# A change to a kernel

A Trainium2 kernel in raw Bass. Each change is traced through the code before it is run; then its result is given, and at the end why.

## The inputs

From the reference program:

~~~python
kernel_name = 'mk_gnn_resnorm_d1_gnn_r32_e8a216'
_drawn_inputs = setup_inputs
def setup_inputs(seed: int=0):
    np.random.seed(seed)
    _w = jnp.asarray
    def _rec_inputs():
        import jax
        import jax.numpy as jnp
        _gk = jax.random.key(seed)
        x = -0.0005121 + 1.001 * jax.random.normal(jax.random.fold_in(_gk, 1), (3125, 64), jnp.float32)
        _s = jax.random.randint(jax.random.fold_in(_gk, 2), (25000,), 0, 3125, jnp.int32)
        _d = jax.random.randint(jax.random.fold_in(_gk, 3), (25000,), 0, 3125, jnp.int32)
        _loop = jnp.arange(3125, dtype=jnp.int32)
        src = jnp.concatenate([_s, _d, _loop])
        dst = jnp.concatenate([_d, _s, _loop])
        _o = jnp.argsort(dst, stable=True)
        src = src[_o]
        dst = dst[_o]
        edge_weight1 = jax.random.uniform(jax.random.fold_in(_gk, 12), (53125, 1), jnp.float32, 0.0, 0.999999)
        return (x, src, dst, edge_weight1)
    x, src, dst, edge_weight1 = _rec_inputs()
    def _L0_gnn_setup():
        import jax, jax.numpy as jnp
        import numpy as np
        N_NODES = 50000
        N_EDGES = 25000
        NODE_NF = 64
        HIDDEN_NF = 128
        def _linear_params(key, fan_in, fan_out):
            kw, kb = jax.random.split(key)
            bound = 1.0 / np.sqrt(fan_in)
            W = jax.random.uniform(kw, (fan_in, fan_out), minval=-bound, maxval=bound, dtype=jnp.float32)
            b = jax.random.uniform(kb, (fan_out,), minval=-bound, maxval=bound, dtype=jnp.float32)
            return (W, b)
        key = jax.random.key(seed)
        ks = jax.random.split(key, 8)
        h = jax.random.normal(ks[0], (N_NODES, NODE_NF), dtype=jnp.float32)
        row = jax.random.randint(ks[1], (N_EDGES,), 0, N_NODES)
        col = jax.random.randint(ks[2], (N_EDGES,), 0, N_NODES)
        dist = jax.random.uniform(ks[3], (N_EDGES, 1), dtype=jnp.float32)
        eW1, eb1 = _linear_params(ks[4], 2 * NODE_NF + 1, HIDDEN_NF)
        eW2, eb2 = _linear_params(ks[5], HIDDEN_NF, HIDDEN_NF)
        nW1, nb1 = _linear_params(ks[6], HIDDEN_NF + NODE_NF, HIDDEN_NF)
        nW2, nb2 = _linear_params(ks[7], HIDDEN_NF, NODE_NF)
        return {'h': h, 'row': row, 'col': col, 'dist': dist, 'eW1': eW1, 'eb1': eb1, 'eW2': eW2, 'eb2': eb2, 'nW1': nW1, 'nb1': nb1, 'nW2': nW2, 'nb2': nb2}
    _L0_gnn_all = _L0_gnn_setup()
    _L0_gnn_in = {k: v for k, v in _L0_gnn_all.items() if k in ('eW1', 'eb1', 'eW2', 'eb2', 'nW1', 'nb1', 'nW2', 'nb2')}
    del _L0_gnn_all
    return {'x': x, 'src': src, 'dst': dst, 'edge_weight1': edge_weight1, 'L0_gnn_eW1': _L0_gnn_in['eW1'], 'L0_gnn_eb1': _L0_gnn_in['eb1'], 'L0_gnn_eW2': _L0_gnn_in['eW2'], 'L0_gnn_eb2': _L0_gnn_in['eb2'], 'L0_gnn_nW1': _L0_gnn_in['nW1'], 'L0_gnn_nb1': _L0_gnn_in['nb1'], 'L0_gnn_nW2': _L0_gnn_in['nW2'], 'L0_gnn_nb2': _L0_gnn_in['nb2']}
def setup_inputs(seed=0):
    import zlib
    import numpy as np
    out = dict(_drawn_inputs(seed))
    spreads = {}
    factors = {'edge_weight1': 39.441, 'L0_gnn_nb1': 4.257}
    for name, (base, spread) in spreads.items():
        noise = np.random.default_rng([zlib.crc32(name.encode()), seed]).standard_normal(out[name].shape)
        drawn = base * np.exp(spread * noise) if base else spread * noise
        out[name] = jnp.asarray(drawn.astype(out[name].dtype))
    for name, factor in factors.items():
        out[name] = (out[name] * factor).astype(out[name].dtype)
    return out
~~~

## The kernel

This version passes the check below. Parts that the changes do not touch are left out, as marked.

~~~python
from contextlib import ExitStack
import concourse.bass as bass
from concourse import mybir
F32 = mybir.dt.float32
BF16 = mybir.dt.bfloat16
I32 = mybir.dt.int32
ALU = mybir.AluOpType
ACT = mybir.ActivationFunctionType
AX = mybir.AxisListType
ENG = mybir.EngineType
NODES, NF, HID = 3125, 64, 128
EDGES = 53125
LO = 125
WIN = NODES // LO
EP = 125
ECOL = EDGES // EP
SLOT = 128
GT = 4
SPLITS = 3
EPS = 1e-5
ROUND = 1.5 * 2.0 ** 23
LOAD = [50, 30, 40, 46, 52, 52, 52, 52, 51]
CHUNKS = len(LOAD)
COL0 = [sum(LOAD[:k]) for k in range(CHUNKS)]
EVEN = [n + n % 2 for n in LOAD]
LEFT = WIN * (SLOT - 1)
# ... lines 27 to 29 left out
FULL = [full_tiles(k) for k in range(CHUNKS)]
COLS = [n + WIN for n in FULL]
SURE = [-(-(EP * sum(LOAD[:k + 1]) - LEFT) // SLOT) for k in range(CHUNKS)]
FLUSH = EDGES // SLOT
TILES = FLUSH + WIN
GROUPS = TILES // GT
TABLE = 512
CMAX, NMAX, BATCH = max(COLS), max(EVEN), 6
V = 4
# ... lines 39 to 45 stand in the diff
assert all(EP * COL0[k] // SLOT + FULL[k] <= TABLE for k in range(CHUNKS)) and EP * max(LOAD) + SLOT <= 8000
def chunk_of(g):
    for k in range(CHUNKS):
        if GT * (g + 1) <= SURE[k]:
            return k
    return CHUNKS - 1
def laid(k):
# ... lines 53 to 113 stand in the diff
        at(VECTOR, 85 + 2 * i, (RESIDUAL, 0, i))
    for s in list(VECTOR):
        for name, k, i in VECTOR[s]:
            if name == READ:
                at(TENSOR, s + 1, (LAY, k, 0))
# ... lines 119 to 130 stand in the diff
PAIR_SPANS = [(a, min(a + 4, len(PAIRS))) for a in range(0, len(PAIRS), 4)]
PARTS = [(s, b, min(b + 4, WIN)) for s in range(1, SPLITS) for b in range(0, WIN, 4)]
# ... lines 133 to 135 left out
def part_use(s, b1):
    if s == 0:
        return USE_PQ + (b1 + 1) // 2 - 1
    return USE_PARTS + PARTS.index((s, (b1 - 1) // 4 * 4, b1))
# ... lines 140 to 144 left out
def build(nc, x, src, dst, edge_weight, eW1, eb1, eW2, eb2, nW1, nb1, nW2, nb2, out):
    with ExitStack() as ctx:
        def sb(name, shape, dt=F32):
            return ctx.enter_context(nc.sbuf_tensor(name, shape, dt))
        def ps(name, shape, dt=F32):
            return ctx.enter_context(nc.psum_tensor(name, shape, dt))
# ... lines 151 to 166 left out
        ident_b = sb("ident_b", [128, 128], BF16)
        minus_b = sb("minus_b", [128, 128], BF16)
        pick_b = sb("pick_b", [SPLITS, SPLITS * SPLITS], BF16)
        before = sb("before", [128, 128])
        ones = sb("ones", [128, 128])
# ... lines 172 to 175 left out
        bw_in = sb("bw_in", [1, 2, HID])
        bw_part = sb("bw_part", [SPLITS, 2, SPLITS, HID], BF16)
        b2_rows = sb("b2_rows", [SPLITS, GT, HID], BF16)
# ... lines 179 to 209 left out
        dest_row = sb("dest_row", [1, V, WIN])
        dest_t = sb("dest_t", [1, 2, WIN])
        dest_col = sb("dest_col", [V * WIN, 1])
        upto_col = sb("upto_col", [WIN, 1])
        ge = sb("ge", [WIN, CMAX])
        queue_f = sb("queue_f", [1, CHUNKS + 1])
        queue_i = sb("queue_i", [1, CHUNKS + 1], I32)
# ... lines 217 to 225 stand in the diff
        lay = sb("lay", [128, 1 + SPLITS, CMAX], BF16)
        layT = sb("layT", [CMAX, 1 + SPLITS, SLOT], BF16)
        q_index = sb("q_index", [128, TABLE], I32)
        p_at = sb("p_at", [1, TABLE], I32)
# ... lines 230 to 243 stand in the diff
        squared = sb("squared", [LO, GT, NF])
# ... lines 245 to 254 stand in the diff
        upto_ps = [t[0:WIN, 66:67] for t in flat_ps]
# ... lines 256 to 263 stand in the diff
                 "v_done ident_ready consts_ready agg_clear work_ready work_read wc_in "
                 "b2_ps_ready b2_copied q_stored enc_ready load_ready "
                 "totals_ready offsets_ready dest_ready dests_ready upto_ready window_ready window_read rest_ready restT_ps_ready restT_ready "
                 "to_ready hots_ready sort_mm sorted_ready index_ready sort_read w_split w_parted "
                 "hot_ready layT_ps_ready layT_ready hotT_ready hot32_ready step_ready pre_ready h1_ready e_ready e2_ready seg_ready "
                 "agg_added agg_whole hx_ps_ready hx_ready x_centred hid_ps_ready hid_summed hid_ready y_ready y_read ln_var ln_squares ln_sd ln_done out_stored").split()
        (src_in, src_rest_in, dst_in, w_landed, x_in, w1_in, b2_in_sem, w2_in, nodes_in, iotas_ready, fills_ready, zeros_ready,
# ... lines 271 to 273 left out
         to_ready, hots_ready, sort_mm, sorted_ready, index_ready, sort_read, w_split, w_parted,
         hot_ready, layT_ps_ready, layT_ready, hotT_ready, hot32_ready, step_ready, pre_ready, h1_ready, e_ready, e2_ready, seg_ready,
         agg_added, agg_whole, hx_ps_ready, hx_ready, x_centred, hid_ps_ready, hid_summed, hid_ready, y_ready, y_read, ln_var, ln_squares, ln_sd, ln_done, out_stored) = (
# ... lines 277 to 279 left out
        slots_in = [sem(f"slots_in{i}") for i in range(AHEAD)]
        HOTS = 1 + V
        FILLS = 7
# ... lines 283 to 291 stand in the diff
            return flat[:, at].rearrange("p (t e) -> p t e", e=width)
        def windows_of(t, n):
# ... lines 294 to 297 left out
        def _(sp):
            def load_nodes(c0, c1, landed):
                for a, b in ROWS:
                    sp.dma_start(src_i[a:b, c0:c1], src.rearrange("(p t) -> p t", p=EP)[a:b, c0:c1]).then_inc(landed, 16)
# ... lines 302 to 308 left out
            sp.dma_start(bw_in[:, 0, :], eb2.rearrange("(a f) -> a f", a=1)).then_inc(b2_in_sem, 16)
            sp.dma_start(bw_in[:, 1, :], eW1[2 * NF:2 * NF + 1, :]).then_inc(b2_in_sem, 16)
# ... lines 311 to 313 left out
            sp.dma_start(n1a_sb[:], nW1[NF:NF + HID, :]).then_inc(nodes_in, 16)
            sp.dma_start(nb1_sb[:], nb1.rearrange("(f a) -> f a", a=1)).then_inc(nodes_in, 16)
            sp.dma_start(n2_sb[:], nW2).then_inc(nodes_in, 16)
            sp.dma_start(nb2_sb[:], nb2.rearrange("(a f) -> a f", a=1).to_broadcast([LO, NF])).then_inc(nodes_in, 16)
# ... lines 318 to 323 left out
            sp.wait_ge(b2_copied, SPLITS)
# ... lines 325 to 328 left out
            def store_slots(k):
                n = FULL[k]
                sp.wait_ge(layT_ready, k + 1)
# ... lines 332 to 335 left out
                sp.dma_start(by_tile[where], layT[0:n]).then_inc(lay_stored[k % 2], 16)
                sp.wait_ge(lay_stored[k % 2], 16 * (k // 2 + 1))
                if k == CHUNKS - 1:
                    sp.dma_start(by_tile[FLUSH:TILES], layT[n:n + WIN]).then_inc(lay_stored[1 - k % 2], 16)
                    sp.wait_ge(lay_stored[1 - k % 2], 16 * ((k - 1) // 2 + 2))
            for g in range(GROUPS):
                if g == 0 or chunk_of(g) != chunk_of(g - 1):
                    store_slots(chunk_of(g))
                if g >= AHEAD:
                    sp.wait_ge(*first_done(g - AHEAD))
                    sp.wait_ge(hotT_ready, g - AHEAD + 1)
                slots = slot_table[:, GT * g:GT * g + GT, :].rearrange("v t s -> v (t s)")
                sp.dma_start(lo_wide[:, g % AHEAD, :], slots[0:1].to_broadcast([128, GT * SLOT])).then_inc(slots_in[g % AHEAD], 16)
                sp.dma_start(hotT[LO:128, g % AHEAD, :], slots[1:1 + SPLITS]).then_inc(slots_in[g % AHEAD], 16)
# ... lines 350 to 356 left out
        def _(act):
            A = nc.scalar
# ... lines 359 to 363 left out
            def clear(t):
                A.activation(t[:], ones[:, 0:1].to_broadcast([HID, NODES]), ACT.Copy, scale=0.0).then_inc(agg_clear, 1)
# ... lines 366 to 371 left out
            def load_twice(v, a, b):
                t = w_in if v == 0 else enc_i[:, v - 1, :]
                A.activation(load[:, a:b, v, :], twice(high(t, a, b)), ACT.Copy).then_inc(load_ready, 1)
# ... lines 375 to 378 left out
            def split_weights(k):
# ... lines 380 to 384 left out
                A.activation(lay[:, 1, 0:c], bank[:, 0, 0:c], ACT.Copy)
                if k < CHUNKS - 1:
                    A.activation(rest[:], bank[:, :, n:n + WIN], ACT.Copy).then_inc(rest_ready, 1)
                act.wait_ge(w_split, k + 1)
                A.activation(lay[:, 0, 0:c], lo_i[:, 0:c], ACT.Copy)
                A.activation(lay[:, 2:4, 0:c], w_rest[:, 1:3, 0:c], ACT.Copy).then_inc(w_parted, 1)
            def turn_lay(k):
# ... lines 392 to 401 stand in the diff
                A.activation(xT[0:r, q0:q1, :],
                             work_ps[n % 4][0:r, 0:(q1 - q0) * LO].rearrange("p (b l) -> p b l", b=q1 - q0),
                             ACT.Copy).then_inc(work_read, 1)
            for q, (b0, b1) in enumerate(PAIRS):
                n = b1 - b0
                act.wait_ge(work_ready, USE_PQ + q + 1)
                both = work_ps[(USE_PQ + q) % 4][0:LO, 0:2 * n * HID].rearrange("p (q b f) -> p q b f", q=2, b=n)
                A.activation(p_table[0:LO, b0:b1, 0, :], both[:, 0], ACT.Copy)
                A.activation(q_sb[:, b0:b1, :], both[:, 1], ACT.Copy).then_inc(work_read, 1)
# ... lines 411 to 415 left out
            def copy_part(i):
                s, b0, b1 = PARTS[i]
                act.wait_ge(work_ready, USE_PARTS + i + 1)
                A.activation(p_table[0:LO, b0:b1, s, :],
                             work_ps[(USE_PARTS + i) % 4][0:LO, 0:(b1 - b0) * HID].rearrange("p (b f) -> p b f", b=b1 - b0),
                             ACT.Copy).then_inc(work_read, 1)
            for s in range(SPLITS):
# ... lines 423 to 432 stand in the diff
                copy_part(i)
                if i == 7:
                    split_weights(0)
                    turn_lay(0)
                if i == 9:
                    load_coded(1)
# ... lines 439 to 447 stand in the diff
                    act.wait_ge(*second_done(m - 2))
                A.activation(h1[:, m % 2, :], pre_ps[m % 2][:], ACT.Silu, bias=eb1_sb[:, 0:1]).then_inc(h1_ready, 1)
            def silu2(m):
                act.wait_ge(*second_done(m))
                if m >= 2:
                    act.wait_ge(*seg_done(m - 2))
                A.activation(e2[:, m % 2, :], e_ps[m % 2][:], ACT.Silu).then_inc(e2_ready, 1)
            def node_x(n):
# ... lines 456 to 458 left out
                A.activation(hx[:, b0 * LO:b1 * LO], hid_banks[n][:, 0:(b1 - b0) * LO], ACT.Copy).then_inc(hx_ready, 1)
# ... lines 460 to 473 left out
            def squares(i):
                act.wait_ge(y_read, i + 1)
                for b in range(*OUT_SPANS[i]):
                    summed = sum(OUT_SPANS[j][1] - OUT_SPANS[j][0] for j in ACT_SQUARES if j < i) + b - OUT_SPANS[i][0]
                    act.wait_ge(ln_var, summed)
                    A.activation(square[:], yc[:, b, :], ACT.Square, accum_out=stat[:, 1, b:b + 1]).then_inc(ln_var, 1)
            def deviation(i):
# ... lines 481 to 483 left out
                A.activation(stat[:, 2, b0:b1], stat[:, 1, b0:b1], ACT.Sqrt, bias=eps_sb[:, 0:1],
                             scale=1.0 / NF).then_inc(ln_sd, 1)
            for m in range(GROUPS):
                if m > TIGHT:
                    silu2(m - 1)
# ... lines 489 to 498 stand in the diff
                    elif name == LAY:
                        turn_lay(k)
                if m in CODED_STEP:
                    load_coded(CODED_STEP[m])
                for name, n, i in TENSOR.get(m, ()):
                    if name == NODE_X:
                        node_x(n)
                n = m - FLUSH_GROUP - 3
                if n == 1:
# ... lines 508 to 513 stand in the diff
            hidden(5)
            squares(1)
# ... lines 516 to 522 left out
        def _(pool):
# ... lines 524 to 526 left out
            P.iota(dest_i[:], pattern=[[128, V], [1, WIN]], base=0, channel_multiplier=0).then_inc(iotas_ready, 1)
# ... lines 528 to 553 left out
        def _(pe):
            def mm(o, lhsT, rhs, start, stop, **kw):
                return nc.tensor.matmul(o, lhsT, rhs, start=start, stop=stop, **kw)
            def sort(k, i):
                c, n = COLS[k], BAT0[k] + i
                a, m = batches(k)[i]
                if i == 0:
# ... lines 561 to 573 stand in the diff
                    pe.wait_ge(dest_ready, k + 1)
                    mm(upto_ps[k % 2], tiles_upto[0:1, :], ones[0:1, 0:1], True, True)
                    mm(dest_ps[k % 2], dest_row[:].rearrange("p v b -> p (v b)"), ones[0:1, 0:1], True, True).then_inc(dests_ready, 1)
                elif name == WINDOW:
                    pe.wait_ge(upto_ready, k + 1)
                    mm(window_ps[k % 2][:, 0:FULL[k]], ones[0:WIN - 1, 0:1], ge[0:WIN - 1, 0:FULL[k]], True, True) \
                        .then_inc(window_ready, 1)
                elif name == SORT:
                    sort(k, i)
                elif name == LAY:
                    pe.wait_ge(w_parted, k + 1)
# ... lines 585 to 596 stand in the diff
                    mm(sort_ps[k % 2][:, :, 0:COLS[k]], restT[:], dest_hot[:, :, 0:COLS[k]], False, True) \
                        .then_inc(sorted_ready, 1)
                elif name == NODE_X:
                    node_x(k)
            pe.wait_ge(x_in, 32)
            pe.wait_ge(ident_ready, 1)
            for n, (q0, q1) in enumerate(PAIR_SPANS):
                for q in range(q0, q1):
                    b0, b1 = PAIRS[q]
                    last = nc.tensor.transpose(work_ps[n % 4][0:(b1 - b0) * NF, (q - q0) * LO:(q - q0 + 1) * LO],
                                               x_sb[:, b0 * NF:b1 * NF], ident_f[0:LO, 0:LO])
                last.then_inc(work_ready, 1)
# ... lines 609 to 621 left out
            def p_part(i):
# ... lines 623 to 630 left out
                for t in range(s):
                    last = mm(o, minus_b[0:LO, 0:LO], p_table[0:LO, b0:b1, t, :], False, t == s - 1)
                last.then_inc(work_ready, 1)
# ... lines 634 to 637 left out
            part(WINDOW, 0, 0)
            pe.wait_ge(b2_in_sem, 32)
            for s in range(SPLITS):
# ... lines 641 to 654 stand in the diff
                sort(0, i)
                if i in (1, 3, 5, 7):
                    p_parts(1)
            p_flat = p_table[:].rearrange("p b s f -> p (b s f)")
            def first_layer(m):
                if m == 0 or chunk_of(m) != chunk_of(m - 1):
                    pe.wait_ge(w_split, chunk_of(m) + 1)
                windows = nc.values_load_multi_w_load_instructions(
                    p_at[0:1, GT * m:GT * m + GT], engines=(ENG.PE,), min_val=0, max_val=(WIN - 1) * SPLITS * HID,
                    skip_runtime_bounds_check_because="a window's number is a count of 24 comparisons")[1]
                pe.wait_ge(rows_in[m % RING], 16 * GT * (m // RING + 1))
                pe.wait_ge(hotT_ready, m + 1)
                pe.wait_ge(slots_in[m % AHEAD], 32 * (m // AHEAD + 1))
                if m >= 2:
                    pe.wait_ge(h1_ready, m - 1)
                for j in range(GT):
                    o = pre_ps[m % 2][:, j * 128:(j + 1) * 128]
                    mm(o, q_rows[:, m % RING, j, :], ident_f[:], True, False, is_transpose=True)
                    for s in range(SPLITS):
                        last = mm(o, p_flat[:, bass.ds(windows[j] + s * HID, HID)],
                                  hotT[:, m % AHEAD, j * 128:(j + 1) * 128], False, s == SPLITS - 1)
                return last
            def second_layer(m):
                pe.wait_ge(h1_ready, m + 1)
                if m >= 2:
                    pe.wait_ge(e2_ready, m - 1)
                mm(e_ps[m % 2][:], ones3[:], b2_rows[:].rearrange("p j f -> p (j f)"), True, False)
                for j in range(GT):
                    last = mm(e_ps[m % 2][:, j * HID:(j + 1) * HID], h1[:, m % 2, j * 128:(j + 1) * 128], w2_sb[:],
                              False, j == GT - 1)
                return last
# ... lines 686 to 696 stand in the diff
                out = windows_of(hid_banks[n], n)
                firsts = [b0 + (b0 + e) % 2 for e in range(2) if b0 + (b0 + e) % 2 < b1]
                for first in firsts:
                    q0, q1 = first // 2, (b1 - 1 - first) // 2 + first // 2 + 1
                    last = mm(out[:, first - b0:b1 - b0:2, :], n1x_sb[:, first % 2, :], xT[:, q0:q1, :],
                              first == firsts[0], stop and first == firsts[-1])
                return last
            def node_x(n):
                pe.wait_ge(w_parted, CHUNKS)
                pe.wait_ge(nodes_in, 96)
                pe.wait_ge(zeros_ready, 5)
                if n >= 2:
                    pe.wait_ge(hx_ready, n - 1)
                x_part(n, True).then_inc(hx_ps_ready, 1)
            def hidden(n):
# ... lines 712 to 714 left out
                elif n < 6:
                    pe.wait_ge(hid_summed, n - 1)
                pe.wait_ge(agg_whole, n + 1)
                pe.wait_ge(agg_added, GT * (FLUSH_GROUP + n + 1))
                mm(hid_banks[n][:, 0:(b1 - b0) * LO], n1a_sb[:], agg[0][:, b0 * LO:b1 * LO], n < 6, True) \
                    .then_inc(hid_ps_ready, 1)
            def node_out(i):
# ... lines 722 to 728 left out
                for b in range(b0, b1):
                    at = b - SPANS[n][0]
                    h = hT_first[:] if at < 0 else hT[:, n % 4, at * LO:(at + 1) * LO]
                    last = mm(y_banks[i][0:LO, (b - b0) * NF:(b - b0 + 1) * NF], h, n2_sb[:], True, True)
                last.then_inc(y_ready, 1)
# ... lines 734 to 738 left out
            part(DEST, 1, 0)
            p_parts(1)
            part(WINDOW, 1, 0)
# ... lines 742 to 744 left out
            pe.wait_ge(b2_copied, SPLITS + 1)
            pe.wait_ge(w2_in, 32)
            for m in range(GROUPS):
# ... lines 748 to 767 stand in the diff
                    hidden(0)
                if n >= 1:
                    hidden(n)
                if m == GROUPS - 2:
                    node_out(0)
            segment(GROUPS - 1).then_inc(seg_ready, 1)
# ... lines 774 to 780 left out
        def _(dve):
            D = nc.vector
            steps = [0]
# ... lines 784 to 807 left out
            def nodes(a, b):
                then(D.tensor_copy(node_f[:, a:b], src_i[:, a:b]))
                then(D.tensor_scalar(lo_t[:, a:b], node_f[:, a:b], 1.0 / WIN, -(WIN // 2) / WIN, ALU.mult, ALU.add))
                then(D.tensor_scalar(lo_f[:, a:b], lo_t[:, a:b], ROUND, -ROUND, ALU.add, ALU.add))
                then(D.scalar_tensor_tensor(win_b[:, a:b], lo_f[:, a:b], -float(WIN), node_f[:, a:b], ALU.mult, ALU.add))
# ... lines 813 to 821 left out
            def part(name, k, i):
# ... lines 823 to 825 left out
                n, m, c0 = LOAD[k], EVEN[k], COL0[k]
# ... lines 827 to 839 left out
                elif name == TOTAL:
                    done(scanned[k, 2])
                    mark(D.tensor_copy(run_end[:], count3[:, :, m - 1]))
                    for a, b in WSPLIT:
                        last = mark(D.tensor_copy(run_prev[:, a + 1:b], count3[:, a:b - 1, m - 1]))
# ... lines 845 to 901 left out
                elif name == WINDOW:
# ... lines 903 to 905 left out
                    mark(D.tensor_scalar(p_at[0:1, where], window_ps[k % 2][:, 0:FULL[k]], float(SPLITS * HID), None, ALU.mult))
# ... lines 907 to 909 left out
                    if k == CHUNKS - 1:
                        mark(D.tensor_scalar(p_at[0:1, FLUSH:TILES], iota_f[0:1, 0:WIN], float(SPLITS * HID), None, ALU.mult))
                        then(D.tensor_scalar(agg_at[0:1, FLUSH:TILES], iota_f[0:1, 0:WIN], float(LO), None, ALU.mult))
                elif name == SORT:
# ... lines 914 to 921 stand in the diff
                if i == 0:
                    dve.wait_ge(nodes_in, 96)
                    then(D.tensor_tensor(yc, yc, nb2_sb[:].unsqueeze(1).to_broadcast(wide), ALU.add))
                    then(D.tensor_reduce(n2_sum[:], n2_sb[:], AX.X, ALU.add))
                    then(D.scalar_tensor_tensor(n2_sb[:], n2_sum[:].to_broadcast([HID, NF]), -1.0 / NF, n2_sb[:], ALU.mult, ALU.add))
                elif i == 1:
                    mark(D.tensor_reduce(stat[:, 3, 0:HALF], yc[:, 0:HALF, :], AX.X, ALU.add))
                elif i == 2:
# ... lines 930 to 934 left out
            def queue(k):
                if k and k not in starts:
                    starts[k] = nc.values_load_multi_w_load_instructions(
                        queue_i[0:1, k:k + 1], engines=(ENG.DVE,), min_val=0, max_val=EP * COL0[k] // SLOT,
                        skip_runtime_bounds_check_because="no more full tiles than edges / 128")[1][0]
                return starts.get(k, 0)
            def pairs(ap):
                return ap.rearrange("p v (a b) -> p v a b", b=2)
# ... lines 943 to 954 stand in the diff
                    return iota0_b[0:EP, 0:width].rearrange("p (a b) -> p a b", b=2).unsqueeze(1) \
                        .to_broadcast([EP, m, width // 2, 2])
                def each(t, width):
                    return t.unsqueeze(2).to_broadcast([EP, m, width // 2, 2])
                made = mark(D.tensor_tensor(pairs(col_hot[:, q, 0:m, 0:c]), iota(c), each(col2[:, a:a + m, :], c), ALU.is_equal))
                D.tensor_tensor(pairs(row_hot[:, q, 0:m, :]), iota(SLOT), each(row2[:, a:a + m, :], SLOT),
                                ALU.is_equal).then_inc(hots_ready, 1)
                done(made)
                for v in range(V):
                    D.tensor_tensor(pairs(load_hot[:, q, 0:m, v, 0:c]), pairs(col_hot[:, q, 0:m, 0:c]),
                                    each(load[:, c0:c0 + m, v, :], c), ALU.mult).then_inc(hots_ready, 1)
            def read_sorted(k):
# ... lines 967 to 974 left out
                if k == 0:
                    dve.wait_ge(sort_mm, len(batches(0)))
                else:
                    dve.wait_ge(sorted_ready, k)
                    dve.wait_ge(w_parted, k)
# ... lines 980 to 1002 left out
            def one_hots(g):
                if g >= 3:
                    dve.wait_ge(hot32_ready, g - 2)
                D.tensor_tensor(pairs(hot[:, g % 3]),
                                iota1_b[:].rearrange("p (a b) -> p a b", b=2)[:, 0:63].unsqueeze(1).to_broadcast([128, GT, 63, 2]),
                                lo2[:, GT * g:GT * g + GT, :].unsqueeze(2).to_broadcast([128, GT, 63, 2]),
                                ALU.is_equal).then_inc(hot_ready, 1)
            def one_hots_turned(g):
                dve.wait_ge(slots_in[g % AHEAD], 32 * (g // AHEAD + 1))
                D.tensor_scalar(hotT[0:LO, g % AHEAD, :], lo_wide[0:LO, g % AHEAD, :], next_p[0:LO, 0:1], None,
                                ALU.is_equal).then_inc(hotT_ready, 1)
            def add_segments(m):
                if m <= FLUSH_GROUP:
                    windows = nc.values_load_multi_w_load_instructions(
                        agg_at[0:1, GT * m:GT * m + GT], engines=(ENG.DVE,), min_val=0, max_val=(WIN - 1) * LO,
                        skip_runtime_bounds_check_because="a window's number is a count of 24 comparisons")[1]
                    dve.wait_ge(*seg_done(m))
                    for j in range(GT):
# ... lines 1021 to 1033 stand in the diff
                o = agg[0][:, b0 * LO:b1 * LO]
                D.tensor_tensor(o, o, agg[1][:, b0 * LO:b1 * LO], ALU.add).then_inc(agg_whole, 1)
# ... lines 1036 to 1044 left out
            def add_out(i):
# ... lines 1046 to 1050 left out
                D.tensor_tensor(yc[:, b0:b1, :], yc[:, b0:b1, :],
                                y_banks[i][0:LO, 0:w * NF].rearrange("p (b f) -> p b f", b=w), ALU.add).then_inc(y_read, 1)
# ... lines 1053 to 1058 left out
            def scale(i):
# ... lines 1060 to 1062 left out
                D.tensor_tensor(yc[:, b0:b1, :], yc[:, b0:b1, :],
                                stat[:, 0, b0:b1].unsqueeze(2).to_broadcast([LO, b1 - b0, NF]), ALU.mult).then_inc(ln_done, 1)
            dve.wait_ge(fills_ready, FILLS)
            dve.wait_ge(src_in, 32)
            nodes(*CODED[0])
            for name, i in ((MATCH, 0), (SCAN, 0), (SCAN, 1), (TOTAL, 0)):
                part(name, 0, i)
            dve.wait_ge(w_landed, 32)
            dve.wait_ge(dst_in, 32)
            encode(*CODED[0])
            for name, i in ((OFFSET, 0), (SUM, 0), (SUM, 1), (DEST, 0), (SLOTS, 0), (SORT, 0), (SORT, 1), (WINDOW, 0)):
                part(name, 0, i)
# ... lines 1075 to 1098 stand in the diff
                if n == 0:
                    merge(0)
# ... lines 1101 to 1135 left out
~~~

## The check

Each version is built for the chip and then run in the instruction-level simulator with its race detector on. The run must end, and the outputs must be finite and agree with the reference within bounds. A version can fail by a data race, a semaphore race, a deadlock, NaN or inf, wrong values, a read of memory that it has not written, or a refusal by the build. The simulator fills memory that was never written with NaN and refuses most reads of bytes that still belong to an earlier tile.

## Change 1, to the kernel above

~~~diff
--- before.py
+++ after.py
@@ -39,7 +39,9 @@
 HALF = WIN // 2 + 1
 WSPLIT = [(0, HALF), (HALF, WIN)]
 RING = 6
-AHEAD = 4
+AHEAD = 6
+HOTS32 = 5
+SORTS = 3
 ENC = 8192
 TAG = 1 << 29
 assert sum(LOAD) == ECOL and TILES % GT == 0 and all(n % 2 == 0 for n in LOAD[:-1]) and V * CMAX <= 512
@@ -53,61 +55,64 @@
     return COLS[k] if k == CHUNKS - 1 else FULL[k]
 def batches(k):
     return [(a, min(BATCH, LOAD[k] - a)) for a in range(0, LOAD[k], BATCH)]
-MATCH, SCAN, TOTAL, OFFSET, SUM, SLOTS, DEST, WINDOW, SORT, READ, CARRY, CLOSE, ENCODE, NODE_X, RESIDUAL, LAY = (
+MATCH, SCAN, TOTAL, OFFSET, SUM, SLOTS, DEST, WINDOW, SORT, READ, CARRY, CLOSE, ENCODE, NODES_OF, NODE_X, RESIDUAL, LAY = (
     "match", "scan", "total", "offset", "sum", "slots", "dest", "window", "sort", "read", "carry", "close", "encode",
-    "node_x", "residual", "lay")
+    "nodes_of", "node_x", "residual", "lay")
 VECTOR, TENSOR = {}, {}
 def at(table, step, *parts):
     table.setdefault(step, []).extend(parts)
-def sorts(k, *steps):
-    for i, s in enumerate(steps):
-        at(VECTOR, s, (SORT, k, i))
-        at(TENSOR, s, (SORT, k, i))
-    assert len(steps) == len(batches(k))
+def sorts(k, hots, steps):
+    for i, (v, t) in enumerate(zip(hots, steps)):
+        at(VECTOR, v, (SORT, k, i))
+        at(TENSOR, t, (SORT, k, i))
+    assert len(hots) == len(steps) == len(batches(k))
 def plan():
     at(TENSOR, 0, (CARRY, 1, 0))
-    sorts(1, 0, 0, 1, 1, 1)
+    sorts(1, [0, 0, 0, 1, 1], [0, 0, 0, 1, 1])
     at(TENSOR, 1, (CLOSE, 1, 0))
-    at(VECTOR, 2, (READ, 1, 0), (ENCODE, 2, 0), (MATCH, 2, 0), (SCAN, 2, 0), (SCAN, 2, 1), (TOTAL, 2, 0))
-    at(TENSOR, 2, (OFFSET, 2, 0))
-    at(VECTOR, 3, (OFFSET, 2, 0), (SUM, 2, 0), (SUM, 2, 1))
-    at(TENSOR, 3, (DEST, 2, 0))
-    at(VECTOR, 4, (DEST, 2, 0), (SLOTS, 2, 0))
-    at(TENSOR, 4, (WINDOW, 2, 0))
-    at(TENSOR, 5, (CARRY, 2, 0))
-    sorts(2, 4, 4, 5, 5, 6, 6, 6)
-    at(VECTOR, 4, (WINDOW, 2, 0))
-    at(TENSOR, 6, (CLOSE, 2, 0))
-    at(VECTOR, 7, (READ, 2, 0), (ENCODE, 3, 0), (MATCH, 3, 0), (SCAN, 3, 0), (SCAN, 3, 1), (TOTAL, 3, 0))
-    at(TENSOR, 7, (OFFSET, 3, 0))
-    at(VECTOR, 8, (OFFSET, 3, 0), (SUM, 3, 0), (SUM, 3, 1))
-    at(TENSOR, 8, (DEST, 3, 0))
-    at(VECTOR, 9, (DEST, 3, 0), (SLOTS, 3, 0), (ENCODE, 4, 0))
-    at(TENSOR, 9, (WINDOW, 3, 0))
-    at(TENSOR, 10, (CARRY, 3, 0))
-    sorts(3, 10, 10, 11, 11, 12, 12, 13, 13)
-    at(VECTOR, 10, (WINDOW, 3, 0))
-    at(TENSOR, 13, (CLOSE, 3, 0))
-    at(VECTOR, 14, (READ, 3, 0))
+    at(VECTOR, 1, (NODES_OF, 2, 0))
+    at(VECTOR, 2, (READ, 1, 0), (MATCH, 2, 0), (SCAN, 2, 0))
+    at(VECTOR, 3, (SCAN, 2, 1), (TOTAL, 2, 0))
+    at(TENSOR, 3, (OFFSET, 2, 0))
+    at(VECTOR, 4, (OFFSET, 2, 0), (SUM, 2, 0), (ENCODE, 2, 0))
+    at(TENSOR, 4, (DEST, 2, 0))
+    at(VECTOR, 5, (SUM, 2, 1), (DEST, 2, 0), (SLOTS, 2, 0))
+    at(TENSOR, 5, (WINDOW, 2, 0))
+    at(TENSOR, 6, (CARRY, 2, 0))
+    at(VECTOR, 6, (WINDOW, 2, 0))
+    sorts(2, [5, 6, 6, 7, 7, 8, 8], [6, 6, 7, 7, 8, 8, 8])
+    at(TENSOR, 8, (CLOSE, 2, 0))
+    at(VECTOR, 7, (NODES_OF, 3, 0))
+    at(VECTOR, 9, (READ, 2, 0), (MATCH, 3, 0), (SCAN, 3, 0))
+    at(VECTOR, 10, (SCAN, 3, 1), (TOTAL, 3, 0), (ENCODE, 3, 0))
+    at(TENSOR, 10, (OFFSET, 3, 0))
+    at(VECTOR, 11, (OFFSET, 3, 0), (SUM, 3, 0))
+    at(TENSOR, 11, (DEST, 3, 0))
+    at(VECTOR, 12, (DEST, 3, 0), (SUM, 3, 1))
+    at(TENSOR, 12, (WINDOW, 3, 0))
+    at(VECTOR, 13, (WINDOW, 3, 0), (SLOTS, 3, 0), (NODES_OF, 4, 0))
+    at(TENSOR, 13, (CARRY, 3, 0))
+    sorts(3, [13, 14, 14, 15, 16, 16, 17, 18], [14, 15, 15, 16, 17, 17, 18, 18])
+    at(TENSOR, 18, (CLOSE, 3, 0))
+    at(VECTOR, 16, (ENCODE, 4, 0))
+    at(VECTOR, 19, (READ, 3, 0))
     for k in range(4, CHUNKS):
-        a = 15 + 12 * (k - 4)
-        at(VECTOR, a - 2, (MATCH, k, 0))
-        at(VECTOR, a - 1, (SCAN, k, 0))
-        at(VECTOR, a, (SCAN, k, 1), (TOTAL, k, 0))
-        at(TENSOR, a, (OFFSET, k, 0))
-        at(VECTOR, a + 2, (OFFSET, k, 0))
-        at(TENSOR, a + 2, (DEST, k, 0))
-        at(VECTOR, a + 3, (SUM, k, 0))
-        at(VECTOR, a + 4, (DEST, k, 0))
-        at(TENSOR, a + 4, (WINDOW, k, 0))
-        at(VECTOR, a + 5, (SUM, k, 1))
-        at(TENSOR, a + 6, (CARRY, k, 0))
-        at(VECTOR, a + 6, (WINDOW, k, 0), (SLOTS, k, 0))
-        steps = [21, 21, 22, 23, 23, 24, 25, 25, 26] if k == 4 else list(range(a + 6, a + 6 + len(batches(k))))
-        sorts(k, *steps)
-        last = steps[-1]
-        at(TENSOR, last, (CLOSE, k, 0))
-        at(VECTOR, last + 2, (READ, k, 0))
+        r = SURE[k - 1] // GT - 4
+        at(VECTOR, r - 17, (MATCH, k, 0))
+        at(VECTOR, r - 16, (SCAN, k, 0))
+        at(VECTOR, r - 15, (SCAN, k, 1), (TOTAL, k, 0))
+        at(TENSOR, r - 14, (OFFSET, k, 0))
+        at(VECTOR, r - 13, (OFFSET, k, 0))
+        at(VECTOR, r - 12, (SUM, k, 0))
+        at(TENSOR, r - 12, (DEST, k, 0))
+        at(VECTOR, r - 11, (DEST, k, 0), (SUM, k, 1))
+        at(VECTOR, r - 10, (SLOTS, k, 0))
+        at(TENSOR, r - 10, (WINDOW, k, 0))
+        at(VECTOR, r - 9, (WINDOW, k, 0))
+        at(TENSOR, r - 7, (CARRY, k, 0))
+        sorts(k, range(r - 10, r - 1), range(r - 9, r))
+        at(TENSOR, r - 1, (CLOSE, k, 0))
+        at(VECTOR, r, (READ, k, 0))
     for n in range(6):
         at(TENSOR, 84 + 2 * n, (NODE_X, n, 0))
     for i in range(4):
@@ -119,12 +124,10 @@
 plan()
 assert all((READ, k, 0) in sum((VECTOR.get(s, []) for s in range(SURE[k - 1] // GT - 3)), []) for k in range(1, CHUNKS))
 CODED = {0: (0, COL0[1]), 1: (COL0[1], COL0[2]), 2: (COL0[2], COL0[3]), 3: (COL0[3], COL0[4]), 4: (COL0[4], ECOL)}
-CODED_STEP = {3: 2, 8: 3, 10: 4}
-SORT_STEP = [-1] * len(batches(0)) + [s for s in sorted(TENSOR) for name, k, i in TENSOR[s] if name == SORT]
-SIGNALLED = [n for n, s in enumerate(SORT_STEP) if s < 2 or SORT_STEP[n + 2:n + 3] == [s]]
+CODED_STEP = {5: 2, 11: 3, 17: 4}
 BAT0 = [sum(len(batches(j)) for j in range(k)) for k in range(CHUNKS)]
 FLUSH_GROUP = FLUSH // GT
-TIGHT = FLUSH_GROUP
+TIGHT = FLUSH_GROUP - 4
 SPANS = [(max(0, GT * n - FLUSH % GT), GT * n + GT - FLUSH % GT) for n in range(TILES // GT - FLUSH_GROUP)]
 assert SPANS[-1][1] == WIN
 PAIRS = [(b, min(b + 2, WIN)) for b in range(0, WIN, 2)]
@@ -217,9 +220,12 @@
         dest_hot = sb("dest_hot", [V * WIN, V, CMAX], BF16)
         rest = sb("rest", [128, V, WIN], BF16)
         restT = sb("restT", [V * WIN, 128], BF16)
-        row_hot = sb("row_hot", [EP, 2, BATCH, SLOT], BF16)
-        col_hot = sb("col_hot", [EP, 2, BATCH, CMAX], BF16)
-        load_hot = sb("load_hot", [EP, 2, BATCH, V, CMAX], BF16)
+        row_hot = sb("row_hot", [EP, SORTS, BATCH, SLOT], BF16)
+        col_hot = sb("col_hot", [EP, SORTS, BATCH, CMAX], BF16)
+        load_hot_sb = sb("load_hot", [128, SORTS * BATCH * V * CMAX // 2])
+        load_hot = load_hot_sb[0:EP, :].bitcast(BF16).rearrange("p (q m v c) -> p q m v c", q=SORTS, m=BATCH, v=V)
+        hT = load_hot_sb[:, 0:4 * GT * LO].rearrange("p (n l) -> p n l", n=4)
+        hid_sb = load_hot_sb[:, 4 * GT * LO:6 * GT * LO].rearrange("p (n l) -> p n l", n=2)
         lo_i, low_i, w_i = (sb(n, [128, CMAX], I32) for n in ("lo_i", "low_i", "w_i"))
         w_rest = sb("w_rest", [128, 3, CMAX])
         lo2 = sb("lo2", [128, TABLE, 2], BF16)
@@ -230,14 +236,12 @@
         agg_at = sb("agg_at", [1, TABLE], I32)
         q_rows = sb("q_rows", [128, RING, GT, HID])
         hot = sb("hot", [128, 3, GT, LO + 1], BF16)
-        hot32 = sb("hot32", [128, 4, GT, LO])
+        hot32 = sb("hot32", [128, HOTS32, GT, LO])
         lo_wide = sb("lo_wide", [128, AHEAD, GT * SLOT], BF16)
         hotT = sb("hotT", [128, AHEAD, GT * SLOT], BF16)
         h1 = sb("h1", [128, 2, GT * 128])
         e2 = sb("e2", [128, 2, GT * 128])
-        hT = sb("hT", [HID, 4, GT * LO])
         hT_first = sb("hT_first", [HID, LO])
-        hid_sb = sb("hid_sb", [HID, 2, GT * LO])
         n2_sum = sb("n2_sum", [HID, 1])
         yc = x_sb[:].rearrange("p (b f) -> p b f", b=WIN)
         square = sb("square", [LO, NF])
@@ -245,10 +249,9 @@
         stat = sb("stat", [LO, 4, WIN])
         eps_sb = sb("eps_sb", [LO, 1])
         sort_ps = [ps(f"sort_ps{i}", [128, V, 128]) for i in range(2)]
-        turn_ps = ps("turn_ps", [128, 512])
-        layT_ps = turn_ps[0:CMAX, 0:256].bitcast(BF16).rearrange("p (v s) -> p v s", v=1 + SPLITS)
-        restT_ps = turn_ps[0:V * WIN, 256:320].bitcast(BF16)
         flat_ps = [t[:].rearrange("p v c -> p (v c)") for t in sort_ps]
+        layT_ps = [t[0:CMAX, 0:256].bitcast(BF16).rearrange("p (v s) -> p v s", v=1 + SPLITS) for t in flat_ps]
+        restT_ps = [t[0:V * WIN, 256:320].bitcast(BF16) for t in flat_ps]
         earlier_ps = [t[0:EP, 0:WIN] for t in flat_ps]
         all_ps = [t[0:EP, 32:32 + WIN] for t in flat_ps]
         dest_ps = [t[0:V * WIN, 64:65] for t in flat_ps]
@@ -256,8 +259,8 @@
         window_ps = [t[0:1, 128:256] for t in flat_ps]
         pre_ps = [ps(f"pre_ps{i}", [128, 512]) for i in range(2)]
         e_ps = [ps(f"e_ps{i}", [128, 512]) for i in range(2)]
-        seg_ps = ps("seg_ps", [128, 512])
-        y_banks = [e_ps[1], turn_ps, pre_ps[0], e_ps[0], turn_ps, pre_ps[0]]
+        seg_ps = [ps(f"seg_ps{i}", [128, 512]) for i in range(2)]
+        y_banks = [e_ps[1], seg_ps[1], pre_ps[0], e_ps[0], seg_ps[1], pre_ps[0]]
         hid_banks = [flat_ps[0], flat_ps[1]] * 3 + [pre_ps[1]]
         work_ps = [pre_ps[0], pre_ps[1], e_ps[0], e_ps[1]]
         names = ("src_in src_rest_in dst_in w_landed x_in w1_in b2_in_sem w2_in nodes_in iotas_ready fills_ready zeros_ready "
@@ -283,9 +286,11 @@
         def first_done(m):
             return (step_ready, m + 1) if m <= TIGHT else (pre_ready, m - TIGHT)
         def second_done(m):
-            return (step_ready, m + 2) if m < TIGHT else (e_ready, m - TIGHT + 1)
+            return (step_ready, m + 3) if m < TIGHT - 1 else (e_ready, m - TIGHT + 2)
         def seg_done(m):
-            return (step_ready, m + 3) if m < TIGHT - 1 else (seg_ready, m - TIGHT + 2)
+            return (step_ready, m + 5) if m < TIGHT - 3 else (seg_ready, m - TIGHT + 4)
+        def seg_bank(m):
+            return seg_ps[m % 2 if m < TIGHT else 0]
         def table(t, t0, n, width):
             flat = t[:].rearrange("p t e -> p (t e)")
             at = slice(t0 * width, (t0 + n) * width) if isinstance(t0, int) else bass.ds(t0 * width, n * width)
@@ -392,10 +397,10 @@
                 act.wait_ge(layT_ps_ready, k + 1)
                 if k:
                     act.wait_ge(lay_stored[(k - 1) % 2], 16 * ((k - 1) // 2 + 1))
-                A.activation(layT[0:laid(k)], layT_ps[0:laid(k)], ACT.Copy).then_inc(layT_ready, 1)
+                A.activation(layT[0:laid(k)], layT_ps[k % 2][0:laid(k)], ACT.Copy).then_inc(layT_ready, 1)
             def turn_rest(k):
                 act.wait_ge(restT_ps_ready, k)
-                A.activation(restT[:], restT_ps, ACT.Copy).then_inc(restT_ready, 1)
+                A.activation(restT[:], restT_ps[(k - 1) % 2], ACT.Copy).then_inc(restT_ready, 1)
             for n, (q0, q1) in enumerate(PAIR_SPANS):
                 act.wait_ge(work_ready, n + 1)
                 r = 2 * NF if 2 * q1 <= WIN else NF
@@ -423,10 +428,10 @@
                 if s:
                     copy_part(s - 1)
                 act.wait_ge(b2_ps_ready, s + 1)
-                A.activation(bw_part[:, :, s, :], seg_ps[0:SPLITS, 0:2 * HID].rearrange("p (a f) -> p a f", a=2),
+                A.activation(bw_part[:, :, s, :], seg_ps[0][0:SPLITS, 0:2 * HID].rearrange("p (a f) -> p a f", a=2),
                              ACT.Copy).then_inc(b2_copied, 1)
             act.wait_ge(b2_ps_ready, SPLITS + 1)
-            A.activation(b2_rows[:], seg_ps[0:SPLITS, 2 * HID:3 * HID].unsqueeze(1).to_broadcast([SPLITS, GT, HID]),
+            A.activation(b2_rows[:], seg_ps[0][0:SPLITS, 2 * HID:3 * HID].unsqueeze(1).to_broadcast([SPLITS, GT, HID]),
                          ACT.Copy).then_inc(b2_copied, 1)
             clear(agg[1])
             for i in range(2, len(PARTS)):
@@ -439,9 +444,9 @@
             act.wait_ge(w2_in, 32)
             def convert(g):
                 act.wait_ge(hot_ready, g + 1)
-                if g >= 4:
-                    act.wait_ge(*seg_done(g - 4))
-                A.activation(hot32[:, g % 4], hot[:, g % 3, :, 0:LO], ACT.Copy).then_inc(hot32_ready, 1)
+                if g >= HOTS32:
+                    act.wait_ge(*seg_done(g - HOTS32))
+                A.activation(hot32[:, g % HOTS32], hot[:, g % 3, :, 0:LO], ACT.Copy).then_inc(hot32_ready, 1)
             def silu1(m):
                 act.wait_ge(*first_done(m))
                 if m >= 2:
@@ -489,10 +494,13 @@
                 for name, k, i in VECTOR.get(m - 1, ()):
                     if name == READ:
                         split_weights(k)
+                if m >= 1:
+                    convert(m - 1)
                 silu1(m)
-                if 1 <= m <= TIGHT:
+                if 2 <= m <= TIGHT:
+                    silu2(m - 2)
+                if m == TIGHT:
                     silu2(m - 1)
-                convert(m)
                 for name, k, i in TENSOR.get(m, ()):
                     if name == CARRY:
                         turn_rest(k)
@@ -508,6 +516,7 @@
                     hidden(0)
                 if n >= 1:
                     hidden(n)
+            convert(GROUPS - 1)
             silu2(GROUPS - 1)
             hidden(4)
             squares(0)
@@ -561,13 +570,14 @@
                     pe.wait_ge(window_read, k + 1)
                 pe.wait_ge(hots_ready, HOTS * n + HOTS)
                 for b in range(m):
-                    last = mm(sort_ps[k % 2][:, :, 0:c], row_hot[:, n % 2, b, :], load_hot[:, n % 2, b, :, 0:c],
+                    last = mm(sort_ps[k % 2][:, :, 0:c], row_hot[:, n % SORTS, b, :], load_hot[:, n % SORTS, b, :, 0:c],
                               a + b == 0, k == 0 and a + b == LOAD[k] - 1)
-                if n in SIGNALLED:
-                    last.then_inc(sort_mm, 1)
+                last.then_inc(sort_mm, 1)
             def part(name, k, i):
                 if name == OFFSET:
                     pe.wait_ge(totals_ready, k + 1)
+                    if k >= 2:
+                        pe.wait_ge(restT_ready, k - 1)
                     mm(earlier_ps[k % 2], before[0:EP, 0:EP], total[:], True, True)
                     mm(all_ps[k % 2], ones[0:EP, 0:EP], total[:], True, True).then_inc(offsets_ready, 1)
                 elif name == DEST:
@@ -585,12 +595,12 @@
                     if k:
                         pe.wait_ge(restT_ready, k)
                     for v in range(1 + SPLITS):
-                        last = nc.tensor.transpose(layT_ps[0:laid(k), v, :], lay[:, v, 0:laid(k)], ident_b[:])
+                        last = nc.tensor.transpose(layT_ps[k % 2][0:laid(k), v, :], lay[:, v, 0:laid(k)], ident_b[:])
                     last.then_inc(layT_ps_ready, 1)
                 elif name == CARRY:
                     pe.wait_ge(rest_ready, k)
                     pe.wait_ge(layT_ready, k)
-                    nc.tensor.transpose(restT_ps, rest[:].rearrange("p v b -> p (v b)"), ident_b[:]).then_inc(restT_ps_ready, 1)
+                    nc.tensor.transpose(restT_ps[(k - 1) % 2], rest[:].rearrange("p v b -> p (v b)"), ident_b[:]).then_inc(restT_ps_ready, 1)
                 elif name == CLOSE:
                     pe.wait_ge(to_ready, k)
                     pe.wait_ge(restT_ready, k)
@@ -641,14 +651,14 @@
                 if s:
                     p_parts(1)
                     pe.wait_ge(b2_copied, s)
-                last = mm(seg_ps[0:SPLITS, 0:2 * HID], ones[0:1, 0:SPLITS], bw_in[:].rearrange("p a f -> p (a f)"), True, s == 0)
+                last = mm(seg_ps[0][0:SPLITS, 0:2 * HID], ones[0:1, 0:SPLITS], bw_in[:].rearrange("p a f -> p (a f)"), True, s == 0)
                 for t in range(s):
-                    last = mm(seg_ps[0:SPLITS, 0:2 * HID], minus_b[0:SPLITS, 0:SPLITS], bw_part[:, :, t, :], False, t == s - 1)
+                    last = mm(seg_ps[0][0:SPLITS, 0:2 * HID], minus_b[0:SPLITS, 0:SPLITS], bw_part[:, :, t, :], False, t == s - 1)
                 last.then_inc(b2_ps_ready, 1)
             sort(0, 0)
             pe.wait_ge(b2_copied, SPLITS)
             for s in range(SPLITS):
-                last = mm(seg_ps[0:SPLITS, 2 * HID:3 * HID], pick_b[:, SPLITS * s:SPLITS * (s + 1)], bw_part[:, 0, s, :],
+                last = mm(seg_ps[0][0:SPLITS, 2 * HID:3 * HID], pick_b[:, SPLITS * s:SPLITS * (s + 1)], bw_part[:, 0, s, :],
                           s == 0, s == SPLITS - 1)
             last.then_inc(b2_ps_ready, 1)
             for i in range(1, len(batches(0))):
@@ -686,11 +696,13 @@
             def segment(m):
                 pe.wait_ge(e2_ready, m + 1)
                 pe.wait_ge(hot32_ready, m + 1)
-                if m >= 1:
+                if m >= TIGHT:
                     pe.wait_ge(agg_added, m * GT)
+                elif m >= 2:
+                    pe.wait_ge(agg_added, (m - 1) * GT)
                 for j in range(GT):
-                    last = mm(seg_ps[:, j * LO:(j + 1) * LO], e2[:, m % 2, j * HID:(j + 1) * HID],
-                              hot32[:, m % 4, j, :], True, True)
+                    last = mm(seg_bank(m)[:, j * LO:(j + 1) * LO], e2[:, m % 2, j * HID:(j + 1) * HID],
+                              hot32[:, m % HOTS32, j, :], True, True)
                 return last
             def x_part(n, stop):
                 b0, b1 = SPANS[n]
@@ -748,20 +760,24 @@
                 last = first_layer(m)
                 if m > TIGHT:
                     last.then_inc(pre_ready, 1)
-                if 1 <= m <= TIGHT:
-                    last = second_layer(m - 1)
-                if m <= TIGHT:
-                    for name, k, i in TENSOR.get(m, ()):
-                        part(name, k, i)
                 if 2 <= m <= TIGHT:
-                    last = segment(m - 2)
+                    last = second_layer(m - 2)
+                if 4 <= m <= TIGHT:
+                    last = segment(m - 4)
                 if m <= TIGHT:
                     last.then_inc(step_ready, 1)
+                for name, k, i in TENSOR.get(m, ()):
+                    part(name, k, i)
+                if m == TIGHT:
+                    segment(m - 3).then_inc(seg_ready, 1)
+                    second_layer(m - 1).then_inc(e_ready, 1)
+                    segment(m - 2).then_inc(seg_ready, 1)
+                    second_layer(m).then_inc(e_ready, 1)
                 if m >= TIGHT:
                     segment(m - 1).then_inc(seg_ready, 1)
                 if m == GROUPS - 1:
                     pe.wait_ge(y_read, 1)
-                if m >= TIGHT:
+                if m > TIGHT:
                     second_layer(m).then_inc(e_ready, 1)
                 n = m - FLUSH_GROUP - 2
                 if n == 1:
@@ -914,8 +930,9 @@
                     sort(k, i)
                 elif name == READ:
                     read_sorted(k)
+                elif name == NODES_OF:
+                    nodes(*CODED[k])
                 elif name == ENCODE:
-                    nodes(*CODED[k])
                     encode(*CODED[k])
             def residual(i):
                 wide = [LO, WIN, NF]
@@ -943,12 +960,9 @@
             def sort(k, i):
                 c, n = COLS[k], BAT0[k] + i
                 a, m = batches(k)[i]
-                q, c0 = n % 2, COL0[k] + a
-                if n >= 2:
-                    if n - 2 in SIGNALLED:
-                        dve.wait_ge(sort_mm, SIGNALLED.index(n - 2) + 1)
-                    else:
-                        dve.wait_ge(step_ready, SORT_STEP[n - 2] + 1)
+                q, c0 = n % SORTS, COL0[k] + a
+                if n >= SORTS:
+                    dve.wait_ge(sort_mm, n - SORTS + 1)
                 if i == 0:
                     dve.wait_ge(load_ready, 1 + (V - 1) * (min(k, 4) + 1))
                 def iota(width):
@@ -1021,13 +1035,13 @@
                         if m * GT + j >= 2:
                             dve.wait_ge(agg_added, m * GT + j - 1)
                         o = agg[j % 2][:, bass.ds(windows[j], LO)]
-                        D.tensor_tensor(o, o, seg_ps[:, j * LO:(j + 1) * LO], ALU.add).then_inc(agg_added, 1)
+                        D.tensor_tensor(o, o, seg_bank(m)[:, j * LO:(j + 1) * LO], ALU.add).then_inc(agg_added, 1)
                 else:
                     dve.wait_ge(agg_whole, m - FLUSH_GROUP + 1)
                     dve.wait_ge(*seg_done(m))
                     for j in range(GT):
                         o = agg[0][:, (GT * m + j - FLUSH) * LO:(GT * m + j - FLUSH + 1) * LO]
-                        D.tensor_tensor(o, o, seg_ps[:, j * LO:(j + 1) * LO], ALU.add).then_inc(agg_added, 1)
+                        D.tensor_tensor(o, o, seg_bank(m)[:, j * LO:(j + 1) * LO], ALU.add).then_inc(agg_added, 1)
             def merge(n):
                 b0, b1 = SPANS[n]
                 dve.wait_ge(agg_added, GT * (FLUSH_GROUP + 1))
@@ -1075,24 +1089,25 @@
             for i in range(2, len(batches(0))):
                 sort(0, i)
             read_sorted(0)
-            one_hots(0)
             dve.wait_ge(src_rest_in, 32)
-            for name, i in ((ENCODE, 0), (MATCH, 0), (SCAN, 0), (SCAN, 1), (TOTAL, 0), (OFFSET, 0), (SUM, 0), (DEST, 0), (SUM, 1),
+            for name, i in ((NODES_OF, 0), (ENCODE, 0), (MATCH, 0), (SCAN, 0), (SCAN, 1), (TOTAL, 0), (OFFSET, 0), (SUM, 0), (DEST, 0), (SUM, 1),
                             (SLOTS, 0), (WINDOW, 0)):
                 part(name, 1, i)
                 if name == OFFSET:
                     one_hots_turned(0)
-                    one_hots_turned(1)
             dve.wait_ge(agg_clear, 2)
             for m in range(GROUPS):
-                if m + 2 < GROUPS:
-                    one_hots_turned(m + 2)
-                if 3 <= m <= TIGHT:
+                if 6 <= m <= TIGHT:
+                    add_segments(m - 6)
+                if m + 1 < GROUPS:
+                    one_hots_turned(m + 1)
+                one_hots(m)
+                if m == TIGHT:
+                    add_segments(m - 5)
+                    add_segments(m - 4)
                     add_segments(m - 3)
                 if m >= TIGHT:
                     add_segments(m - 2)
-                if m + 1 < GROUPS:
-                    one_hots(m + 1)
                 for name, k, i in VECTOR.get(m, ()):
                     part(name, k, i)
                 n = m - FLUSH_GROUP - 2
~~~

### Trace

1. The hunks, in order.
- Constants: AHEAD 4→6, new HOTS32=5, SORTS=3.
- `sorts`/`plan`: separate Vector and Tensor steps, new NODES_OF, chunks 4 to 8 placed from `r`.
- CODED_STEP moved, SIGNALLED removed, TIGHT=FLUSH_GROUP-4.
- `row_hot`, `col_hot`, `load_hot` get three slots; `hT` and `hid_sb` alias `load_hot_sb`.
- `hot32` gets five slots.
- `turn_ps` removed; `layT_ps` and `restT_ps` move into the `sort_ps` banks.
- Two `seg_ps` banks; `y_banks` uses `seg_ps[1]`.
- `second_done`, `seg_done`, `seg_bank`.
- Scalar: bank indices, `convert`, loop order.
- Tensor: `sort_mm` on every batch, new `restT_ready` wait in OFFSET, bank indices, `segment`, main loop (parts after `step_ready`, guard `m <= TIGHT` dropped).
- Vector: ENCODE split, `sort` wait, `add_segments` banks, loop order.

2. Numbers. FLUSH=415, TILES=440, GROUPS=110, FLUSH_GROUP=103, TIGHT=99. LEFT=3175. SURE = 25, 54, 93, 138, 189, 239, 290, 341, 391, so SURE//4 = 6, 13, 23, 34, 47, 59, 72, 85. For k=4..8, r = 30, 43, 55, 68, 81. Batches: 9, 5, 7, 8, then 9 each, matching the step lists. READ steps 2, 9, 19, 30, 43, 55, 68, 81 against assert limits 2, 9, 19, 30, 43, 55, 68, 81: the assert holds.

3. PSUM count: 2 sort + 2 pre + 2 e + 2 seg = 8 banks. SBUF: `lo_wide` and `hotT` add 4096 bytes, `hot32` 2000, the three hot tables one more slot each, and `hT`/`hid_sb` free 12000. CMAX comes from `full_tiles`, left out, so the total cannot be formed. The `hid_sb` slice ends at 3000 and `load_hot_sb` has 36·CMAX columns, so CMAX≥84 is needed; `full_tiles` is not printed.

4. Completion helpers. Step m issues first(m), second(m-2), segment(m-4) and then increments `step_ready` to m+1. second(m) at step m+2 gives m+3 for m≤97, and segment(m) gives m+5 for m≤95. Both agree with the helpers. Tail: `seg_ready` 1, 2, 3 belong to segments 96, 97, 98, and m-TIGHT+4 gives 1 at 96. `e_ready` 1, 2 belong to 98, 99, and m-TIGHT+2 gives 1 at 98. `pre_ready` is 1 at m=100. All consistent.

5. Segment banks. segment(m) for m<99 waits `agg_added ≥ (m-1)*GT`, which is add_segments(m-2) finished, the last reader of that parity. segment(99) uses bank 0 and waits 396, covering 98. Vector adds 0..93 by step 99, then 94, 95, 96, 97, then m-2 up to 107; the remainder is left out. Does Vector stall Tensor? add_segments(m-6) at Vector step m needs Tensor step m-2, and Tensor step s needs add(s-6), the first item of Vector step s. No cycle appears there. `seg_ps[1]` last serves segment 97, whose add precedes segment(99), which precedes the later `node_out` writes.

6. Tail order at m=99. Scalar: silu2(98) is the `m == TIGHT` line, after convert(98), silu1(99), silu2(97). Tensor: segment(96) needs add(94), which Vector reaches after one_hots(99), which needs `hot32_ready ≥ 97`, convert(96) at Scalar step 97. second(98) needs `e2_ready ≥ 97`, silu2(96) at step 98. silu2(98) needs `e_ready` 1 and seg_done(96). second(99) needs silu2(97). segment(98) needs silu2(98) and add(96). Each wait points backwards in the chain.

7. `hot32` and `hot`. convert(g) waits seg_done(g-5) before reusing slot g%5; at Scalar step g+1 this needs Tensor step g-1. one_hots(g) waits convert(g-3). `convert(GROUPS - 1)` is added after the loop, giving 110 increments. one_hots(m) at Vector step m reads `lo2` of a chunk READ four steps earlier on the same engine.

8. Turned one-hots. `one_hots_turned(m + 1)` covers 1..109 plus the early 0. The slot store for chunk 1 precedes group 6: READ at Vector 2, LAY at Tensor 3, `turn_lay` at Scalar 3, needed at Vector step 5. For chunk 4: LAY at 31, group 34 turned at Vector 33. No cycle. SP waits first_done(g-6) before the slot is refilled.

9. `layT_ps[k % 2]` overwrites the sort bank of chunk k. Readers are `read_sorted(k)` on Vector and `split_weights(k)` on Scalar. LAY waits `w_parted ≥ k+1`, incremented by the last Scalar copy, after `act.wait_ge(w_split, k + 1)`. Where `read_sorted` increments `w_split` is left out.

10. `restT_ps[(k - 1) % 2]` is written by CARRY(k) after `layT_ready ≥ k`, so Scalar's read of that bank is finished. The next Tensor writer of the bank is OFFSET(k+1), which now waits `restT_ready ≥ k`. Chunk 2: OFFSET at Tensor 3 waits turn_rest(1) at Scalar 0. Chunk 3: Tensor 10 after Scalar 6. Chunk 4: Tensor 16 after 13. Chunk 5: r-14 = 29, CARRY(4) at 23. Closed by the new wait.

11. Does a transpose clear the bits of an open sort group? The Trainium skill, PSUM — Partial Sum Buffer, states that a 2-byte transpose clears the bits of its bank. CARRY(k) writes bank (k-1)%2 while sort(k) accumulates in k%2. LAY(k-1) at step r(k-1)+1 writes bank (k-1)%2. Are OFFSET(k+1), DEST and WINDOW of the other parity? They use (k+1)%2. The open group in k%2 is untouched until CLOSE.

12. CARRY(k) must come after LAY(k-1) in Tensor's order, since it waits `layT_ready ≥ k`. k=2: LAY(1) at 3, CARRY at 6. k=3: 10, 13. k=4: 20, 23. k=5: 31, 36. k=6: LAY(5) at 44, CARRY at 48. k=7: 56, 61. k=8: 69, 74. All in order.

13. Overlap between chunks. Chunk 4 MATCH at 13, SCAN 14 and 15, OFFSET at Vector 17, SUM at 18, DEST 19, while chunk 3 sorts on Vector until 18 and is READ at 19. OFFSET(4) at Tensor 16 uses bank 0, free since turn_rest(3). In Vector step 18 SORT(3,7) precedes SUM(4,0); SLOTS(4) comes at 20. Chunk 6: SUM at 43, after the last sort of chunk 5 at 41 and READ at 43. `dest_hot` is read by CLOSE(k) at r-1; chunk 6's DEST at 44 follows READ(5), which waited `sorted_ready`. Chunk 4's DEST at 19 follows READ(3). The bodies of these parts are left out.

14. Sort ring. Vector batch n waits `sort_mm ≥ n-2`, batch n-3 done on Tensor. Chunk 2: batch 3 at Vector 7 needs batch 0 at Tensor 6. WINDOW(k) on Vector at r-9 precedes sort(k,1) and Tensor's first sort at r-9 waits `window_read`. For chunk 2, Vector WINDOW at 6 needs Tensor 5, which needs Vector DEST at 5. Scalar `load_coded` at 5, 11, 17 follows ENCODE at 4, 10, 16 and precedes the first sorts at 5, 13, 20. No cycle.

15. Aliasing of `hT`/`hid_sb`. The last `load_hot` reads are Tensor sorts at step 80. `hid_sb` and `hT` are written after `hid_ps_ready`, an increment on a later matmul, and matmuls complete in order.

16. Dropped guard: TENSOR holds no step above 94, so nothing repeats. `step_ready` no longer covers parts; its only printed user for that, the SORT_STEP wait, is removed.

17. No printed line shows a fault. The riskiest new accesses are the transposes into the sort banks, closed by `pe.wait_ge(w_parted, k + 1)`, `pe.wait_ge(layT_ready, k)` and `pe.wait_ge(restT_ready, k - 1)`. A race in unprinted parts or SBUF space remains possible. The forecast is a pass.

Verdict before the run: it passes the check (chance of passing: 66 in 100).

### Result

The version failed with a data race.

~~~text
PsumBankConflict: PSUM bank conflict (core 0): PE WRITE(sort_ps0) and the earlier Activation READ(sort_ps0) both use PSUM bank 0, partitions 0-31, and nothing orders them: the earlier instruction is Activation instruction #368 and engine PE is only synchronized with Activation instructions through #367.
Prior Instruction I-1547 : ACT Activation wait:S[lay_stored1]>=64 out=[dt.bfloat16@layT_set:[[512, 100], [1, 512]]] in=[dt.bfloat16@sort_ps0_set:[[1024, 100], [1, 512]], 0, 1, 0] func=ActivationFunctionType.Copy  update:S[layT_ready]++1
Current Instruction I-13209 :  PE Matmult wait:S[zeros_ready]>=5 out=[dt.float32@sort_ps0_set:[[512, 128], [1, 125]]] in=[dt.float32@xT_set:[[1625, 128], [1, 125]], dt.float32@n1x_sb_set:[[256, 128], [1, 128]]] start_tensor_calc=True stop_tensor_calc=True tile_size=(128, 128) tile_position=(0, 0)  update:S[hx_ps_ready]++1
~~~

## Trying a fix

The Scalar read is `turn_lay(8)`: its wait is 16*((8-1)//2+1) = 64 on `lay_stored1`, and it reads `layT_ps[0]`. The PE write is the first matmul of `node_x(0)`, 125 columns of `hid_banks[0]`, the same `sort_ps0`. PE waits there for `w_parted`, which `split_weights(8)` raises before `turn_lay(8)` runs; nothing there waits for the later copy, Scalar #368. Change 1 caused this by moving `layT_ps` from `turn_ps` into the `sort_ps` banks, which made `layT_ready` the bank's release. The repair here has `node_x` wait for all nine copies. That covers chunk 7's bank, used by `node_x(1)`, too. Earlier chunks are safe: `CARRY(k)` waits for `layT_ready` k before `OFFSET(k+1)` and its successors reuse bank (k-1)%2.

~~~diff
--- before.py
+++ after.py
@@ -716,4 +716,5 @@
             def node_x(n):
                 pe.wait_ge(w_parted, CHUNKS)
+                pe.wait_ge(layT_ready, CHUNKS)
                 pe.wait_ge(nodes_in, 96)
                 pe.wait_ge(zeros_ready, 5)
~~~

`layT_ready` at 9 follows the read named in the message, so both halves of the bank are free before `node_x` writes. No cycle appears: LAY(8) is Tensor step 82, `turn_lay(8)` Scalar step 82, and its store of chunk 7 belongs to group 72, all before Tensor step 84. No memory is added. The run stopped before the tail with its aliased `hT` and `hid_sb`, partly unprinted, so a hidden second fault is the main risk. Chance of passing: 80 in 100.

The patched version passed the check.

The pass confirms that the wait closes the reported race and starts no deadlock in the simulator; the patched version was not run on a chip. It is a cure: the wait counts the read's own increment. It gives up only the overlap of `node_x(0)` with `turn_lay(8)`. Later `node_x` calls gain no order from it, and chunk 7's copy was already covered by `CARRY(8)`. A wait ahead of `node_x(0)` alone would also do.

## Why change 1 failed

The rule comes from the Trainium skill, PSUM — Partial Sum Buffer: two engines on one bank and quadrant need a semaphore between them. Before the change, `split_weights` held Scalar's last read of the sort bank before `node_x`, so `w_parted` was guard enough. By that page, an overlap on a chip ends the run with status 1004 and mostly gives the colliding reader wrong data, here the copy into `layT`.

The trace in hindsight. Step 9 checked only what comes before the write: "LAY waits `w_parted ≥ k+1`". It never asked who next writes the bank after `turn_lay(k)` reads it, although step 10 asked exactly that for `restT_ps`. No step visited `node_x`, and step 16 used its steps only as a bound ("no step above 94").

The printed `hid_banks = [flat_ps[0], flat_ps[1]] * 3 + [pre_ps[1]]` and `(NODE_X, n, 0)` at `84 + 2 * n` show the gap, so "No printed line shows a fault" in step 17 is false. The first two waits that step 17 lists guard the transposes' own writes, the third the matmul writes in OFFSET; none of them counts the read in `turn_lay(8)` before `node_x(0)` writes.

Step 10's "next Tensor writer of the bank is OFFSET(k+1)" also fails at k=8. There the next writer of bank 1 is `node_x(1)`, ordered by `pe.wait_ge(restT_ready, k)` in LAY(8). The SBUF space and unprinted races that step 17 left open did not stop the patched version.

To carry over. When a PSUM view moves into a bank shared under other names, list every alias of that bank. For each new access, on the last trip above all, check that the next access of the same bank and quadrant from another engine waits, itself or earlier in its queue, on that access's own increment or on one ordered after it, since an unchanged wait may now fire before it.
